# Transformer block: multi-head attention, layer normalisation and a gated feed-forward network

A Trainium2 kernel in raw Bass, and a series of changes to it. Each change is traced through the code, then its result is given.

The kernel runs 16 batches of 1024 tokens, and each batch takes 64 attention steps made of 4 head groups, 2 token halves and 8 token tiles. TensorE writes scores to PSUM banks 0 to 3, ScalarE takes the exponential, and `products` accumulates each 8-step segment in an accumulator bank that VectorE transposes and divides by the row sums. Between the steps TensorE also works through a list of ring items, which are projections for the next batch and the output projection, normalisation transposes and feed-forward of the previous one, and VectorE drains them in order. The sync engine's DMAs load inputs, pass the split queries and keys through DRAM and store results, while GPSIMD handles squares, maxima, powers and low parts. Order between the engines comes from counting semaphores such as `ring_fill`, `ring_free`, `pv_done` and `acc_free`, whose targets are computed from the batch number.

## The inputs

The reference program's inputs, by name, type and shape:

~~~text
L0_attn_x: float32 [16, 1024, 256]
L0_attn_Wq: float32 [256, 256]
L0_attn_bq: float32 [256]
L0_attn_Wk: float32 [256, 256]
L0_attn_bk: float32 [256]
L0_attn_Wv: float32 [256, 256]
L0_attn_bv: float32 [256]
L0_attn_Wo: float32 [256, 256]
L0_attn_bo: float32 [256]
L0_ffn_w_gate: int32 [768, 256]
L0_ffn_w_up: int32 [768, 256]
L0_ffn_w_down: int32 [256, 768]
~~~

## The kernel

This version passes the check below. Parts that the changes do not touch are left out, as marked.

~~~python
from contextlib import ExitStack
import concourse.bass as bass
from concourse import mybir
F32 = mybir.dt.float32
F16 = mybir.dt.float16
BF16 = mybir.dt.bfloat16
I32 = mybir.dt.int32
ALU = mybir.AluOpType
ACT = mybir.ActivationFunctionType
AX_X = mybir.AxisListType.X
RMAX = bass.bass_isa.ReduceOp.max
P = 128
BATCHES = 16
TOKENS = 1024
DIM = 256
HIDDEN = 768
HEADS = 16
HEAD_DIM = DIM // HEADS
TILES = TOKENS // P
CHUNKS = DIM // P
HCHUNKS = HIDDEN // P
HALF = 512
HALVES = TOKENS // HALF
TPH = TILES // HALVES
GROUP = 4
GROUPS = HEADS // GROUP
CHEADS = P // HEAD_DIM
VW = 2 * HEAD_DIM
VPAIR = 3 * HEAD_DIM
PAIR_HEADS = HEADS // 2
BLOCKS = HALF // VW
EPS = 1e-5
SCORE_SCALE = 1.0 / 16.0
SCORE_BOUND = 70.0
V_BOUND = 2.0 ** 16
NORM_MARGIN = 1.02
NORM_LIMIT = (SCORE_BOUND / SCORE_SCALE) ** 2
W_SCALE = 1.0 / 127.0
W_EXACT = 256.0
H_SCALE = 2.0 ** 14 / (2.0 * 256.0 * 256.0)
Q_PARTS = (0, 0, 1)
K_PARTS = (0, 1, 0)
PARTS = 2
PAIRS = GROUP // 2
ROW_TILE = 64
TOP = 2.0 ** 13
SHIFT_UNIT = 2.0 ** 15
S, U, BIAS, ESC, LIMIT, WIDE_V = 0, 1, 2, 6, 7, 8
ROWS = len(Q_PARTS) * HEAD_DIM
SHIFT_ROWS = 3
STACK = ROWS + SHIFT_ROWS
STEPS = GROUPS * HALVES * TILES
UNITS = 2 * STEPS
SEGMENTS = GROUPS * HALVES
PER_GROUP = HALVES * TILES
QK = 8
RINGS = 2
ACCS = 2
COST = {"xT": (4, 109), "x1T": (4, 109), "qk": (2, 868), "norm": (1, 216), "v": (4, 434), "out": (4, 434),
        "gate": (4, 216), "up": (4, 216), "down": (24, 108)}
PRE, POST = ("xT", "qk", "norm", "v"), ("out", "x1T", "gate", "up", "down")
def some(kind, *js):
    return [(kind, j) for j in js]
def gate_up(*gs):
    return [(kind, g) for g in gs for kind in ("gate", "up")]
FULL = (some("xT", 0, 1, 2, 3) + some("qk", 0, 1, 2, 3) + some("out", 0, 1, 2, 3) + some("qk", 4, 5)
        + some("norm", 0, 1, 2, 3) + some("x1T", 0, 1) + gate_up(0, 1, 2, 3) + some("x1T", 2, 3)
        + gate_up(4, 5, 6, 7, 8, 9, 10, 11) + some("qk", 6, 7) + some("norm", 4, 5) + some("down", 0)
        + some("norm", 6, 7) + some("down", 1, 2, 3) + some("v", 0, 1, 2, 3))
ONLY_POST = [item for item in FULL if item[0] in POST]
FIRST = (some("xT", 0, 1, 2, 3) + some("qk", *range(QK)) + some("norm", *range(QK)) + some("v", 0, 1, 2, 3))
ONLY_PRE = FIRST
def base(b):
    return len(FIRST) if isinstance(b, int) and b == 0 else len(FIRST) + len(ONLY_PRE) + len(FULL) * (b - 1)
PREPARE = 10
XMAX, XMAX_POOL, SCALE = 33, 34, 37
DECIDE, RELOAD = 55, 57
ESC_LOAD = 58
# ... lines 79 to 119 left out
    def place(self, kind, j):
        return self.items.index((kind, j))
PREPARES = [PER_GROUP * g + PREPARE for g in range(GROUPS)]
FULL_PLAN, PRE_PLAN, POST_PLAN = Plan(FULL, PREPARES), Plan(ONLY_PRE, PREPARES), Plan(ONLY_POST, PREPARES[:-1])
LOADS = 4 * len(Q_PARTS)
SHIFT_LOADS = 2 * SHIFT_ROWS
GEN_FILL = GROUP * TILES * HALVES + 1
GEN_FREE = GROUP * TILES * HALVES + 2
def build(nc, x, Wq, bq, Wk, bk, Wv, bv, Wo, bo, w_gate, w_up, w_down, out):
    ctx = ExitStack()
    with ctx:
        def sb(name, shape, dt=F32):
            return ctx.enter_context(nc.sbuf_tensor(name, shape, dt))
        def sem(name):
            return ctx.enter_context(nc.semaphore(name))
# ... lines 135 to 201 left out
        ffn16 = ffn[:, :].bitcast(F16)
        H = HCHUNKS * HALF
        hT = [[ffn16[:, (2 * s + i) * H:(2 * s + i + 1) * H].rearrange("p (c n) -> p c n", c=HCHUNKS)
               for i in range(2)] for s in range(HALVES)]
        X1 = CHUNKS * TOKENS
        x1T = [ffn16[:, 4 * H + i * X1:4 * H + (i + 1) * X1].rearrange("p (c n) -> p c n", c=CHUNKS)
               for i in range(2)]
        in_block = flipped[:, :, :].rearrange("p f (k e) -> p f k e", e=VW)
        scaled_block = scaled[:, :, :].rearrange("p f (k e) -> p f k e", e=VW)
        psum = ctx.enter_context(nc.psum_tensor("psum", [P, 8, HALF], F32))
        bank = [psum[:, i, :] for i in range(8)]
        scores = [psum[:, 2 * s:2 * s + 2, :] for s in range(2)]
        ACC, RING = 4, 4 + ACCS
        parts_dram = nc.dram_tensor("parts_dram", (BATCHES, 4, PARTS, P, TOKENS), F16, kind="Internal").ap()
        bv_spread, wo_bv_made, bo_ready = sem("bv_spread"), sem("wo_bv_made"), sem("bo_ready")
        weights_loaded, ints_loaded, biases_loaded = sem("weights_loaded"), sem("ints_loaded"), sem("biases_loaded")
        bounds_ready, bounds_reduced = sem("bounds_ready"), sem("bounds_reduced")
        xmax_ready, xmax_reduced = sem("xmax_ready"), sem("xmax_reduced")
        scale_ready = sem("scale_ready")
        wmax_ready, wmax_reduced, wide_ready = sem("wmax_ready"), sem("wmax_reduced"), sem("wide_ready")
        consts_ready = sem("consts_ready")
        pool_step, dve_step = sem("pool_step"), sem("dve_step")
        setup_fill, setup_free = sem("setup_fill"), sem("setup_free")
        x_pre_loaded, x_res_loaded, x_res_biased = sem("x_pre_loaded"), sem("x_res_loaded"), sem("x_res_biased")
        ring_fill, ring_free = sem("ring_fill"), sem("ring_free")
# ... lines 227 to 241 left out
        def _(sp):
            for n, w in enumerate((Wq, Wk, Wv, Wo)):
                sp.dma_start(w4_raw[:, n, :, :], w.rearrange("(c p) k -> p c k", p=P)).then_inc(weights_loaded, 16)
            sp.dma_start(x_pre[:, :, :], x_v[0]).then_inc(x_pre_loaded, 16)
            with nc.allow_non_contiguous_dma(reason="three bias vectors, once"):
                sp.dma_start(bqk[:, 0:2], bq.rearrange("(c p) -> p c", p=P)).then_inc(biases_loaded, 16)
                sp.dma_start(bv_col[:, :], bv.rearrange("(c p) -> p c", p=P)).then_inc(biases_loaded, 16)
                sp.dma_start(bqk[:, 2:4], bk.rearrange("(c p) -> p c", p=P)).then_inc(biases_loaded, 16)
            sp.dma_start(bo_all[:, :], bo.partition_broadcast(P)).then_inc(biases_loaded, 16)
            for dst, w in ((gate_raw, w_gate), (up_raw, w_up), (down_raw, w_down)):
                sp.dma_start(dst.bitcast(I32), w.rearrange("(c p) k -> p c k", p=P)).then_inc(ints_loaded, 16)
            def store_parts(n, idx):
                sp.wait_ge(squares_ready, QK * n + 2 * idx + 2)
                sp.dma_start(parts_dram[n, idx].rearrange("j p n -> p j n"), parts[:, idx % 2, :, :]
                             ).then_inc(parts_stored[idx % 2], 16)
            def load_stack(b, g):
                slot, c, odd = g % 2, g // 2, g % 2
                for t, (stack, which) in enumerate(((qstack, Q_PARTS), (kstack, K_PARTS))):
                    src = parts_dram[b, 2 * t + c]
                    for half in range(2):
                        at = ROW_TILE * half
                        for r, part in enumerate(which):
                            sp.dma_start(stack[at + r * HEAD_DIM:at + (r + 1) * HEAD_DIM, slot, :, :],
                                         src[part].rearrange("(h d) n -> d h n", d=HEAD_DIM)[:, odd + 2 * half::4, :]
                                         ).then_inc(stack_loaded[slot], 16)
            def load_shift(b, g):
                sp.wait_ge(shift_ready, GROUPS * b + g + 1)
                n = PAIRS * TILES
                for half in range(2):
                    for r in range(SHIFT_ROWS):
                        at = ROW_TILE * half + ROWS + r
                        sp.dma_start(kstack[at:at + 1, g % 2, :, :].rearrange("o h (t n) -> o (h t) n", t=TILES),
                                     shift_parts[n * half:n * (half + 1), r, :]).then_inc(shift_loaded, 16)
            def store_result(b):
                for s in range(2):
                    sp.wait_ge(y_ready, 4 * b + 2 * (s + 1))
                    sp.dma_start(out_v[b][:, TPH * s:TPH * (s + 1), :], x_res[:, TPH * s:TPH * (s + 1), :]
                                 ).then_inc(out_stored, 16)
            sp.wait_ge(ring_free, 4)
            sp.dma_start(x_pre[:, :, :], x_v[1]).then_inc(x_pre_loaded, 16)
            for idx in range(4):
                store_parts(0, idx)
            for s in range(2):
                sp.wait_ge(parts_stored[s], 32)
            load_stack(0, 0)
            load_shift(0, 0)
            def batch(b, first, last, ahead=2):
                if not first:
                    sp.wait_ge(scores_ready, UNITS * b)
                load_stack(b, 1)
                if not last:
                    sp.wait_ge(ring_free, base(b) + 4)
                    sp.dma_start(x_pre[:, :, :], x_v[ahead:BATCHES][b]).then_inc(x_pre_loaded, 16)
                load_shift(b, 1)
                sp.wait_ge(scores_ready, UNITS * b + 2 * PER_GROUP)
                load_stack(b, 2)
                if not last:
                    store_parts(b + 1, 0)
                    store_parts(b + 1, 1)
                load_shift(b, 2)
                sp.wait_ge(scores_ready, UNITS * b + 4 * PER_GROUP)
                load_stack(b, 3)
                load_shift(b, 3)
                if not last:
                    store_parts(b + 1, 2)
                    store_parts(b + 1, 3)
                    sp.wait_ge(scores_ready, UNITS * b + 6 * PER_GROUP)
                    for s in range(2):
                        sp.wait_ge(parts_stored[s], 32 * (b + 2))
                    load_stack(b + 1, 0)
                    load_shift(b + 1, 0)
                if first:
                    sp.dma_start(x_res[:, :, :], x_v[0]).then_inc(x_res_loaded, 16)
                else:
                    store_result(b - 1)
                    sp.wait_ge(out_stored, 32 * b)
                    sp.dma_start(x_res[:, :, :], x_v[1:BATCHES][b - 1]).then_inc(x_res_loaded, 16)
            batch(0, True, False)
            with sp.Fori(1, BATCHES - 2) as b:
                batch(b, False, False)
            batch(BATCHES - 2, False, False, ahead=1)
            batch(BATCHES - 1, False, True)
            store_result(BATCHES - 1)
            sp.wait_ge(out_stored, 32 * BATCHES)
        @block.gpsimd
        def _(pool):
            step = 0
            def then(ins):
                nonlocal step
                step += 1
                ins.then_inc(pool_step, 1)
                pool.wait_ge(pool_step, step)
            then(nc.gpsimd.memset(ident[:, :], 0.0))
# ... lines 335 to 348 left out
            def reduce_xmax(n):
                pool.wait_ge(xmax_ready, n + 1)
                nc.gpsimd.tensor_tensor(xmax_safe[:, :], xmax[:, :], margin[:, 0:1], ALU.mult)
                pool.drain()
                nc.gpsimd.partition_all_reduce(xmax_all[:, :], xmax_safe[:, :], P, RMAX).then_inc(xmax_reduced, 1)
            def square(j, n, start):
                idx, hf = j // 2, j % 2
                cols = slice(hf * HALF, (hf + 1) * HALF)
                pool.wait_ge(ring_free, start + n + 1)
                nc.gpsimd.tensor_tensor(squares[:, idx, cols], parts[:, idx % 2, 0, cols],
                                        parts[:, idx % 2, 0, cols], ALU.mult).then_inc(squares_ready, 1)
            def reduce_norms(n):
                pool.wait_ge(norm2_ready, n + 1)
                nc.gpsimd.tensor_tensor(norm2_safe[:, :], norm2[:, :], margin[:, :], ALU.mult)
                pool.drain()
                nc.gpsimd.partition_all_reduce(norm2_all[:, :], norm2_safe[:, :], P, RMAX).then_inc(norm2_reduced, 1)
            def make_rstd(j, which, b):
                tiles = slice(2 * j, 2 * j + 2)
                pool.wait_ge(stats_ready, TILES * b + 4 * which + j + 1)
                nc.gpsimd.tensor_tensor(rstd[:, tiles], vareps[:, tiles], minus_half[:, tiles], ALU.pow
                                        ).then_inc(rstd_ready, 1)
            def split_low(g, b):
                hf, hc = g // HCHUNKS, g % HCHUNKS
                pool.wait_ge(h_hi_ready, 2 * HCHUNKS * b + g + 1)
                nc.gpsimd.tensor_tensor(hT[hf][1][:, hc, :], h32[:, g % 2, :], hT[hf][0][:, hc, :], ALU.subtract
                                        ).then_inc(h_lo_ready, 1)
            def take(kind, j, n, start, post):
                if kind == "qk":
                    square(j, n, start)
                elif kind == "up":
                    split_low(j, post)
                else:
                    make_rstd(j, int(kind == "down"), post)
            def add_bias(b):
                pool.wait_ge(x_res_loaded, 16 * (b + 1))
                nc.gpsimd.tensor_tensor(x_res[:, :, :], x_res[:, :, :],
                                        bo_all[:, :].unsqueeze(1).to_broadcast([P, TILES, DIM]), ALU.add
                                        ).then_inc(x_res_biased, 1)
            def batch(b, first, last):
                plan = PRE_PLAN if first else POST_PLAN if last else FULL_PLAN
                for k, places in enumerate(plan.pool):
                    for kind, j, n in places:
                        take(kind, j, n, base(b), b - 1)
                    if k == XMAX_POOL and not last:
                        reduce_xmax(b + 2)
                    if k == DECIDE and not last:
                        reduce_norms(b + 1)
                add_bias(b)
# ... lines 397 to 412 left out
        def _(act):
            score_scale = [act.alloc_register("act_scale_even"), act.alloc_register("act_scale_odd")]
            def load_scale(par):
                act.reg_load(score_scale[par], scales[0:1, par, ESC:ESC + 1].bitcast(I32))
            def hi(j, n, start, pre, par, fresh=False):
                idx, hf = j // 2, j % 2
                act.wait_ge(ring_fill, start + n + 1)
                if hf == 0 and not (fresh and idx < 2):
                    act.wait_ge(parts_stored[idx % 2], 32 * pre + 16 * (idx // 2))
                nc.scalar.activation(parts[:, idx % 2, 0, hf * HALF:(hf + 1) * HALF], bank[RING + n % RINGS],
                                     ACT.Identity, bias=scales[:, par, BIAS + idx:BIAS + idx + 1]
                                     ).then_inc(hi_ready, 1)
            def tanh(plan, g, n, start):
                act.wait_ge(ring_fill, start + n + 1)
                if g >= 2:
                    act.wait_ge(ring_free, start + plan.place("up", g - 2) + 1)
                nc.scalar.activation(tanh_out[:, g % 2, :], bank[RING + n % RINGS], ACT.Tanh, scale=0.5 * W_SCALE
                                     ).then_inc(tanh_ready, 1)
            def h_hi(g, n, start):
                act.wait_ge(ring_free, start + n + 1)
                nc.scalar.activation(hT[g // HCHUNKS][0][:, g % HCHUNKS, :], h32[:, g % 2, :], ACT.Copy
                                     ).then_inc(h_hi_ready, 1)
            def batch(b, par, first, last):
                plan = PRE_PLAN if first else POST_PLAN if last else FULL_PLAN
                def extras(k):
                    for kind, j, n in plan.act[k]:
                        if kind == "qk":
                            hi(j, n, base(b), b + 1, 1 - par)
                        elif kind == "gate":
                            tanh(plan, j, n, base(b))
                        else:
                            h_hi(j, n, base(b))
                for k in range(STEPS):
                    for pr in range(2):
                        act.wait_ge(scores_ready, UNITS * b + 2 * k + pr + 1)
                        if pr == 0 and (k >= 2 or not first):
                            act.wait_ge(pv_done, STEPS * b + k - 1)
                        nc.scalar.activation(probs[:, k % 2, 2 * pr:2 * pr + 2, :], scores[pr], ACT.Exp,
                                             scale=score_scale[par]).then_inc(probs_ready, 1)
                    extras(k)
                    if k == ESC_LOAD and not last:
                        load_scale(1 - par)
                for k in range(STEPS, len(plan.act)):
                    extras(k)
# ... lines 457 to 472 left out
        def _(dve):
            steps = 0
            def then(ins):
                nonlocal steps
                steps += 1
                ins.then_inc(dve_step, 1)
                dve.wait_ge(dve_step, steps)
            nc.vector.memset(qstack[:, :, :, :], SHIFT_UNIT).then_inc(consts_ready, 1)
            then(nc.vector.memset(rowmax[:, :], 0.0))
            for f, t in enumerate((WoT, WqT, WkT, WvT)):
                dve.wait_ge(setup_fill, f + 1)
                nc.vector.tensor_copy(t[:, :, :].rearrange("p c n -> p (c n)"), bank[f]).then_inc(setup_free, 1)
            dve.wait_ge(setup_free, 4)
            nc.vector.tensor_reduce(bounds[:, 2:3], WvT[:, :, :].rearrange("p c n -> p (c n)"), AX_X, ALU.max,
# ... lines 487 to 493 left out
            for c in range(CHUNKS):
                ins = nc.vector.tensor_scalar(bv_wide[:, c * P:(c + 1) * P], ident[:, :], 0.0, bv_col[:, c:c + 1],
                                              ALU.mult, ALU.add)
            ins.then_inc(bv_spread, 1)
            dve.wait_ge(wo_bv_made, 1)
            nc.vector.tensor_tensor(bo_all[:, :], bank[ACC][:, 0:DIM], bo_all[:, :], ALU.add).then_inc(bo_ready, 1)
            dve.wait_ge(bounds_reduced, 1)
            then(nc.vector.tensor_scalar(bound_slope[:, 0:1], bounds_all[:, 0:1], NORM_MARGIN / TOP, 1e-25, ALU.mult,
# ... lines 502 to 504 left out
            def find_xmax(n):
                dve.wait_ge(x_pre_loaded, 16 * (n + 1))
                nc.vector.tensor_reduce(xmax[:, :], x_pre[:, :, :].rearrange("p t d -> p (t d)"), AX_X, ALU.max,
                                        apply_absolute_value=True).then_inc(xmax_ready, 1)
# ... lines 509 to 524 left out
            def drain_item(kind, j, n, start, pre, post, par):
                o = bank[RING + n % RINGS]
                scale = scales[:, par, :]
                if kind == "qk":
# ... lines 529 to 531 left out
                    nc.vector.scalar_tensor_tensor(out=parts[:, idx % 2, 1, cols], in0=o,
                                                   scalar=scale[:, BIAS + idx:BIAS + idx + 1],
                                                   in1=parts[:, idx % 2, 0, cols], op0=ALU.add, op1=ALU.subtract
                                                   ).then_inc(ring_free, 1)
                    return
                if kind == "gate":
                    dve.wait_ge(tanh_ready, 2 * HCHUNKS * post + j + 1)
                    gated = tanh_out[:, j % 2, :]
                    nc.vector.scalar_tensor_tensor(out=gated, in0=gated, scalar=1.0, in1=o, op0=ALU.add, op1=ALU.mult
                                                   ).then_inc(ring_free, 1)
                    return
                dve.wait_ge(ring_fill, start + n + 1)
                if kind == "xT":
                    hf, c = j // 2, j % 2
                    nc.vector.tensor_scalar(xT[:, c, hf * HALF:(hf + 1) * HALF], o, scale[:, S:S + 1], None, ALU.mult
                                            ).then_inc(ring_free, 1)
                elif kind == "norm":
                    nc.vector.tensor_reduce(norms[:, j:j + 1], o, AX_X, ALU.max).then_inc(ring_free, 1)
                    if j == QK - 1:
                        dve.drain()
                        nc.vector.tensor_reduce(norm2[:, 0:2], norms[:, :].rearrange("p (t j) -> p t j", t=2), AX_X,
                                                ALU.max).then_inc(norm2_ready, 1)
                elif kind == "v":
                    vt = v[:, par, 2 * j:2 * j + 2, :, :].rearrange("p t r (e d) -> p (t r) e d", d=HEAD_DIM)
                    nc.vector.tensor_scalar(vt[:, :, 0::2, :], o.rearrange("p (r e d) -> p r e d", e=2, d=HEAD_DIM),
                                            scale[:, U:U + 1], None, ALU.mult).then_inc(ring_free, 1)
                elif kind == "out":
                    if j == 0:
                        dve.wait_ge(x_res_biased, post + 1)
                    tiles = x_res[:, 2 * j:2 * j + 2, :].rearrange("p t d -> p (t d)")
                    nc.vector.tensor_tensor(tiles, o, tiles, ALU.add).then_inc(ring_free, 1)
                    find_stats(j)
                elif kind == "down":
                    tiles = x_res[:, 2 * j:2 * j + 2, :].rearrange("p t d -> p (t d)")
                    nc.vector.scalar_tensor_tensor(out=tiles, in0=o, scalar=down_scale[:, 0:1], in1=tiles, op0=ALU.mult,
                                                   op1=ALU.add).then_inc(ring_free, 1)
                    find_stats(j)
                elif kind == "x1T":
                    hf, c = j // 2, j % 2
                    cols = slice(hf * HALF, (hf + 1) * HALF)
                    nc.vector.tensor_copy(x1T[0][:, c, cols], o)
                    dve.drain()
                    nc.vector.tensor_tensor(x1T[1][:, c, cols], o, x1T[0][:, c, cols], ALU.subtract
                                            ).then_inc(ring_free, 1)
                elif kind == "up":
                    dve.wait_ge(ring_free, start + n)
                    if j >= 2:
                        dve.wait_ge(h_lo_ready, 2 * HCHUNKS * post + j - 1)
                    nc.vector.scalar_tensor_tensor(out=h32[:, j % 2, :], in0=tanh_out[:, j % 2, :],
                                                   scalar=h_scale[:, 0:1], in1=o, op0=ALU.mult, op1=ALU.mult
                                                   ).then_inc(ring_free, 1)
            def find_stats(j):
                dve.drain()
                for i in range(2):
                    nc.vector.bn_stats(stats[:, 2 * j + i, :], x_res[:, 2 * j + i, :])
                dve.drain()
                for i in range(2):
                    nc.vector.bn_aggr(meanvar[:, 2 * j + i, :], stats[:, 2 * j + i, :])
                dve.drain()
                tiles = slice(2 * j, 2 * j + 2)
                nc.vector.tensor_scalar(vareps[:, tiles], meanvar[:, tiles, 1], EPS, None, ALU.add
                                        ).then_inc(stats_ready, 1)
            def normalise(j, which, b, done):
                dve.wait_ge(rstd_ready, TILES * b + 4 * which + j + 1)
                for t in (2 * j, 2 * j + 1):
                    ins = nc.vector.tensor_scalar(x_res[:, t, :], x_res[:, t, :], meanvar[:, t, 0:1], rstd[:, t:t + 1],
                                                  ALU.subtract, ALU.mult)
                ins.then_inc(done, 1)
            def decide(b, scale):
                dve.wait_ge(norm2_reduced, b + 1)
                nc.vector.tensor_scalar(over[:, :], norm2_all[:, 0:1], norm2_all[:, 1:2],
                                        scale[:, LIMIT:LIMIT + 1], ALU.mult, ALU.is_ge)
                dve.drain()
                nc.vector.tensor_tensor(flag[:, :], over[:, :], scale[:, WIDE_V:WIDE_V + 1], ALU.max
                                        ).then_inc(flag_ready, 1)
            general = dve.alloc_register("dve_general")
            def prepare_shift(n, at, first=False):
                o = bank[RING + at % RINGS]
                with dve.If_eq(general, 1):
                    dve.sem_inc(gen_free, 1)
                    with dve.Fori(0, GROUP) as h:
                        for w in range(TILES * HALVES):
                            dve.wait_ge(gen_fill, GEN_FILL * n + TILES * HALVES * h + w + 1)
                            nc.vector.tensor_reduce(halfmax[:, bass.ds(TILES * HALVES * h + w, 1)], o,
                                                    AX_X, ALU.max).then_inc(gen_free, 1)
                    dve.drain()
                    nc.vector.tensor_reduce(rowmax[:, 0:GROUP * TILES],
                                            halfmax[:, :].rearrange("p (n f) -> p n f", f=HALVES), AX_X, ALU.max
                                            ).then_inc(gen_free, 1)
                    R = GROUP * TILES
                    dve.wait_ge(gen_fill, GEN_FILL * (n + 1))
                    nc.vector.tensor_scalar(shift[0:R, 0, :], o[0:R, 0:P], -1.0 / SHIFT_UNIT, None, ALU.mult)
                    dve.drain()
                    if not first:
                        dve.wait_ge(shift_loaded, 16 * SHIFT_LOADS * n)
                    nc.vector.tensor_copy(shift_parts[:, 0, :], shift[0:R, 0, :])
                    dve.drain()
                    nc.vector.tensor_tensor(shift[0:R, 1, :], shift[0:R, 0, :], shift_parts[:, 0, :], ALU.subtract)
                    dve.drain()
                    nc.vector.tensor_copy(shift_parts[:, 1, :], shift[0:R, 1, :])
                    dve.drain()
                    nc.vector.tensor_tensor(shift_parts[:, 2, :], shift[0:R, 1, :], shift_parts[:, 1, :],
                                            ALU.subtract).then_inc(shift_ready, 1)
                with dve.Else():
                    dve.sem_inc(gen_free, GEN_FREE)
                    if not first:
                        dve.wait_ge(shift_loaded, 16 * SHIFT_LOADS * n)
                    nc.vector.memset(shift_parts[:, :, :], 0.0).then_inc(shift_ready, 1)
            def take_segment(b, s):
                g, hf = s // HALVES, s % HALVES
                c, odd = g // 2, g % 2
                at, sums = odd * HEAD_DIM, (1 - odd) * HEAD_DIM
                dve.wait_ge(pv_done, STEPS * b + TILES * (s + 1))
                nc.vector.transpose(flipped[:, hf, :], bank[ACC + s % ACCS]).then_inc(acc_free, 1)
                dve.drain()
                nc.vector.reciprocal(inv[:, hf, :], in_block[:, hf, :, sums])
                dve.drain()
                nc.vector.tensor_tensor(scaled_block[:, hf, :, at:at + HEAD_DIM], in_block[:, hf, :, at:at + HEAD_DIM],
                                        inv[:, hf, :].unsqueeze(2).to_broadcast([P, BLOCKS, HEAD_DIM]), ALU.mult)
                if odd:
                    dve.drain()
                    nc.vector.transpose(outT[:, c, hf * HALF:(hf + 1) * HALF], scaled[:, hf, :]).then_inc(out_ready, 1)
            def batch(b, par, first, last):
                plan = PRE_PLAN if first else POST_PLAN if last else FULL_PLAN
                for k, places in enumerate(plan.dve):
                    for kind, j, n in places:
                        if kind == "shift":
                            prepare_shift(GROUPS * b + j + 1, plan.unstarted[PER_GROUP * j + PREPARE])
                        elif kind == "x1":
                            normalise(j, 0, b - 1, x1_ready)
                        elif kind == "y":
                            normalise(j, 1, b - 1, y_ready)
                        else:
                            drain_item(kind, j, n, base(b), b + 1, b - 1, 1 - par)
                    if k % TILES == 0 and k < STEPS and (k or not first):
                        if k:
                            take_segment(b, k // TILES - 1)
                        else:
                            take_segment(b - 1, SEGMENTS - 1)
                    if k == XMAX and not last:
                        find_xmax(b + 2)
                    if k == SCALE and not last:
                        find_scale(b + 2, scales[:, par, :])
                    if k == DECIDE and not last:
                        decide(b + 1, scales[:, 1 - par, :])
                        dve.wait_ge(flag_ready, b + 2)
                        nc.vector.tensor_copy(over[:, :], norm2_all[:, 0:1])
                    if k == RELOAD and not last:
                        dve.reg_load(general, flag[0:1, 0:1])
            def tail(b):
                take_segment(b, SEGMENTS - 1)
                start = base(b) + len(ONLY_POST)
                for n, (kind, j) in enumerate(ONLY_POST):
                    drain_item(kind, j, n, start, None, b, 0)
                    if kind in ("out", "down") and j:
                        normalise(j - 1, int(kind == "down"), b, x1_ready if kind == "out" else y_ready)
                    if kind in ("out", "down") and j == 3:
                        normalise(3, int(kind == "down"), b, x1_ready if kind == "out" else y_ready)
# ... lines 690 to 715 left out
            def take_weights(w_parts):
                f = 4
                for t in (gateT, upT, downT):
                    for i in range(3):
                        cols = slice(i * HALF, (i + 1) * HALF)
                        dve.wait_ge(setup_fill, f + 1)
                        ins = nc.vector.tensor_copy(t[:, 0, cols], bank[f % 4])
                        if w_parts == 3:
                            dve.drain()
                            nc.vector.tensor_tensor(w_rest, bank[f % 4], t[:, 0, cols], ALU.subtract)
                            dve.drain()
                            nc.vector.tensor_copy(t[:, 1, cols], w_rest)
                            dve.drain()
                            ins = nc.vector.tensor_tensor(t[:, 2, cols], w_rest, t[:, 1, cols], ALU.subtract)
                        ins.then_inc(setup_free, 1)
                        f += 1
            with dve.If_eq(wide_weights, 1):
                take_weights(3)
            with dve.Else():
                take_weights(1)
            batch(0, 0, True, False)
            with dve.Fori(1, BATCHES - 1, 2) as b:
                batch(b, 1, False, False)
                batch(b + 1, 0, False, False)
            batch(BATCHES - 1, 1, False, True)
            tail(BATCHES - 1)
        @block.tensor
        def _(pe):
            def mm(o, lhsT, rhs, start, stop):
                return nc.tensor.matmul(o, lhsT, rhs, start=start, stop=stop)
            def flip(o, src):
                return nc.tensor.transpose(o, src, ident[:, :])
            pe.wait_ge(consts_ready, 4)
            pe.wait_ge(weights_loaded, 16 * 4)
# ... lines 750 to 756 left out
            def flip_weights(f):
                if f >= 4:
                    pe.wait_ge(setup_free, f - 3)
                for i in range(4):
                    ins = flip(bank[f % 4][:, i * P:(i + 1) * P], tiles[4 * f + i])
                ins.then_inc(setup_fill, 1)
            for f in range(4):
                flip_weights(f)
            pe.wait_ge(setup_free, 4)
            pe.wait_ge(bv_spread, 1)
            for c in range(CHUNKS):
                ins = mm(bank[ACC][:, 0:DIM], bv_wide[:, c * P:(c + 1) * P], WoT[:, c, :],
                         c == 0, c == CHUNKS - 1)
            ins.then_inc(wo_bv_made, 1)
            general = pe.alloc_register("pe_general")
            wide_weights = pe.alloc_register("pe_wide")
            def do_item(plan, n, lo, hi, start, pre, post, w_parts, fresh=False):
# ... lines 774 to 776 left out
                if lo == 0 and not (fresh and n < RINGS):
                    pe.wait_ge(ring_free, start + n - RINGS + 1)
                if kind in ("xT", "x1T"):
                    hf, c = j // 2, j % 2
# ... lines 781 to 787 left out
                elif kind == "qk":
                    idx, hf = j // 2, j % 2
                    w, c = (WqT, WkT)[idx // 2], idx % 2
                    if j < 2 and lo == 0:
                        pe.wait_ge(ring_free, start + plan.place("xT", 2 * hf + 1) + 1)
                    for k in range(lo, hi):
                        ins = mm(o, w[:, k, c * P:(c + 1) * P], xT[:, k, hf * HALF:(hf + 1) * HALF],
# ... lines 795 to 810 left out
                elif kind in ("gate", "up"):
                    w = gateT if kind == "gate" else upT
                    hf, hc = j // HCHUNKS, j % HCHUNKS
                    if kind == "gate" and hc == 0 and lo == 0:
                        pe.wait_ge(ring_free, start + plan.place("x1T", 2 * hf + 1) + 1)
                    for m in range(lo, hi):
                        k, i = m // 2, m % 2
# ... lines 818 to 821 left out
                elif kind == "down":
                    hf = j // 2
                    if j % 2 == 0 and lo == 0:
                        pe.wait_ge(h_lo_ready, 2 * HCHUNKS * post + HCHUNKS * (hf + 1))
                    each = count // 2
                    for m in range(lo, hi):
# ... lines 828 to 833 left out
                if hi == count:
                    ins.then_inc(ring_fill, 1)
            def stack_here(b, g):
                pe.wait_ge(stack_loaded[g % 2], 16 * LOADS * (2 * b + g // 2 + 1))
            def prepare_shift(n, b, g, at, free):
                slot = g % 2
                o = bank[RING + at % RINGS]
                with pe.If_eq(general, 1):
                    stack_here(b, g)
                    pe.wait_ge(ring_free, free)
                    for m in range(GROUP):
                        row, pr = ROW_TILE * (m // PAIRS), m % PAIRS
                        for w in range(TILES * HALVES):
                            t, hf = w // HALVES, w % HALVES
                            pe.wait_ge(gen_free, GEN_FREE * n + TILES * HALVES * m + w + 1)
                            mm(o, kstack[row:row + ROWS, slot, pr, t * P:(t + 1) * P],
                               qstack[row:row + ROWS, slot, pr, hf * HALF:(hf + 1) * HALF], True, True
                               ).then_inc(gen_fill, 1)
                    pe.wait_ge(gen_free, GEN_FREE * (n + 1))
                    flip(o[:, 0:P], rowmax[:, :]).then_inc(gen_fill, 1)
                    pe.wait_ge(shift_ready, n + 1)
                with pe.Else():
                    pe.sem_inc(gen_fill, GEN_FILL)
            def score(b, k, first):
                g, hf, t = k // PER_GROUP, k // TILES % HALVES, k % TILES
                if k % PER_GROUP == 0:
                    stack_here(b, g)
                    pe.wait_ge(shift_loaded, 16 * SHIFT_LOADS * (GROUPS * b + g + 1))
                for pr in range(2):
                    if k or not first:
                        pe.wait_ge(probs_ready, UNITS * b + 2 * k + pr - 1)
                    for half in range(2):
                        at = ROW_TILE * half
                        ins = mm(scores[pr][:, half, :], qstack[at:at + STACK, g % 2, pr, t * P:(t + 1) * P],
                                 kstack[at:at + STACK, g % 2, pr, hf * HALF:(hf + 1) * HALF], True, True)
                    ins.then_inc(scores_ready, 1)
            def products(b, par, k, first):
                g, t = k // PER_GROUP, k % TILES
                pe.wait_ge(probs_ready, UNITS * b + 2 * k + 2)
                if k == 0:
                    pe.wait_ge(ring_free, base(b))
                if t == 0 and (k >= ACCS * TILES or not first):
                    pe.wait_ge(acc_free, SEGMENTS * b + k // TILES - ACCS + 1)
                for h in range(GROUP):
                    at = (g % 2) * HEAD_DIM
                    ins = mm(bank[ACC + k // TILES % ACCS][VW * h:VW * (h + 1), :], v[:, par, t, (g // 2) * GROUP + h, at:at + VW],
                             probs[:, k % 2, h, :], t == 0, t == TILES - 1)
                ins.then_inc(pv_done, 1)
            def batch(b, par, first, last, w_parts):
                plan = PRE_PLAN if first else POST_PLAN if last else FULL_PLAN
                for k in range(STEPS):
                    if k == RELOAD and not last:
                        pe.wait_ge(flag_ready, b + 2)
                    score(b, k, first)
                    if k == RELOAD and not last:
                        pe.reg_load(general, flag[0:1, 0:1])
                    if k:
                        products(b, par, k - 1, first)
                    elif not first:
                        products(b - 1, 1 - par, STEPS - 1, False)
                    if k in plan.unstarted:
                        g, at = k // PER_GROUP, plan.unstarted[k]
                        nb = b if g < GROUPS - 1 else b + 1
                        prepare_shift(GROUPS * b + g + 1, nb, (g + 1) % GROUPS, at, base(b) + at - RINGS + 1)
                    for n, lo, hi in plan.pieces[k]:
                        do_item(plan, n, lo, hi, base(b), b + 1, b - 1, w_parts)
            def everything(w_parts):
                batch(0, 0, True, False, w_parts)
                with pe.Fori(1, BATCHES - 1, 2) as b:
                    batch(b, 1, False, False, w_parts)
                    batch(b + 1, 0, False, False, w_parts)
                batch(BATCHES - 1, 1, False, True, w_parts)
                products(BATCHES - 1, 1, STEPS - 1, False)
                for n in range(len(ONLY_POST)):
                    do_item(POST_PLAN, n, 0, COST[ONLY_POST[n][0]][0], base(BATCHES - 1) + len(ONLY_POST), None,
                            BATCHES - 1, w_parts)
            for n in range(len(FIRST)):
                do_item(PRE_PLAN, n, 0, COST[FIRST[n][0]][0], 0, 0, None, 1, True)
            pe.wait_ge(flag_ready, 1)
            pe.reg_load(general, flag[0:1, 0:1])
            prepare_shift(0, 0, 0, 0, len(FIRST))
# ... lines 915 to 924 left out
_INS = ["L0_attn_x", "L0_attn_Wq", "L0_attn_bq", "L0_attn_Wk", "L0_attn_bk", "L0_attn_Wv", "L0_attn_bv",
        "L0_attn_Wo", "L0_attn_bo", "L0_ffn_w_gate", "L0_ffn_w_up", "L0_ffn_w_down"]
def kernel(**inputs):
# ... lines 928 to 933 left out
    for name in _INS:
        a = _np.ascontiguousarray(inputs[name])
        arrays[f"in_{name}"] = a
        args.append(nc.dram_tensor(f"in_{name}", a.shape, _mybir.dt.from_np(a.dtype), kind="ExternalInput").ap())
    args.append(nc.dram_tensor("out_0", (BATCHES, TOKENS, DIM), _mybir.dt.float32, kind="ExternalOutput").ap())
# ... lines 939 to 942 left out
~~~

## The check

Each version is built for the chip and then run in the instruction-level simulator with its race detector on. The run must end, and the outputs must be finite and agree with the reference within bounds. A version can fail by a data race (a PSUM bank conflict among them), a semaphore race, a deadlock, NaN or inf, wrong values, a read of memory that it has not written, or a refusal by the build. The simulator fills memory that was never written with NaN and refuses most reads of bytes that still belong to an earlier tile.

## Change 1, to the kernel above

This one passes the check and is taken as given; some later changes start from it.

~~~diff
--- before.py
+++ after.py
@@ -211,7 +211,7 @@
         psum = ctx.enter_context(nc.psum_tensor("psum", [P, 8, HALF], F32))
         bank = [psum[:, i, :] for i in range(8)]
         scores = [psum[:, 2 * s:2 * s + 2, :] for s in range(2)]
-        ACC, RING = 4, 4 + ACCS
+        ACC, RING = 4, 5
         parts_dram = nc.dram_tensor("parts_dram", (BATCHES, 4, PARTS, P, TOKENS), F16, kind="Internal").ap()
         bv_spread, wo_bv_made, bo_ready = sem("bv_spread"), sem("wo_bv_made"), sem("bo_ready")
         weights_loaded, ints_loaded, biases_loaded = sem("weights_loaded"), sem("ints_loaded"), sem("biases_loaded")
@@ -642,7 +642,7 @@
                 c, odd = g // 2, g % 2
                 at, sums = odd * HEAD_DIM, (1 - odd) * HEAD_DIM
                 dve.wait_ge(pv_done, STEPS * b + TILES * (s + 1))
-                nc.vector.transpose(flipped[:, hf, :], bank[ACC + s % ACCS]).then_inc(acc_free, 1)
+                nc.vector.transpose(flipped[:, hf, :], bank[ACC]).then_inc(acc_free, 1)
                 dve.drain()
                 nc.vector.reciprocal(inv[:, hf, :], in_block[:, hf, :, sums])
                 dve.drain()
@@ -872,11 +872,11 @@
                 pe.wait_ge(probs_ready, UNITS * b + 2 * k + 2)
                 if k == 0:
                     pe.wait_ge(ring_free, base(b))
-                if t == 0 and (k >= ACCS * TILES or not first):
-                    pe.wait_ge(acc_free, SEGMENTS * b + k // TILES - ACCS + 1)
+                if t == 0 and (k or not first):
+                    pe.wait_ge(acc_free, SEGMENTS * b + k // TILES)
                 for h in range(GROUP):
                     at = (g % 2) * HEAD_DIM
-                    ins = mm(bank[ACC + k // TILES % ACCS][VW * h:VW * (h + 1), :], v[:, par, t, (g // 2) * GROUP + h, at:at + VW],
+                    ins = mm(bank[ACC][VW * h:VW * (h + 1), :], v[:, par, t, (g // 2) * GROUP + h, at:at + VW],
                              probs[:, k % 2, h, :], t == 0, t == TILES - 1)
                 ins.then_inc(pv_done, 1)
             def batch(b, par, first, last, w_parts):
~~~

## Change 2, to the kernel above

~~~diff
--- before.py
+++ after.py
@@ -211,7 +211,7 @@
         psum = ctx.enter_context(nc.psum_tensor("psum", [P, 8, HALF], F32))
         bank = [psum[:, i, :] for i in range(8)]
         scores = [psum[:, 2 * s:2 * s + 2, :] for s in range(2)]
-        ACC, RING = 4, 4 + ACCS
+        ACC, RING = 4, 5
         parts_dram = nc.dram_tensor("parts_dram", (BATCHES, 4, PARTS, P, TOKENS), F16, kind="Internal").ap()
         bv_spread, wo_bv_made, bo_ready = sem("bv_spread"), sem("wo_bv_made"), sem("bo_ready")
         weights_loaded, ints_loaded, biases_loaded = sem("weights_loaded"), sem("ints_loaded"), sem("biases_loaded")
@@ -292,19 +292,28 @@
                 if not last:
                     sp.wait_ge(ring_free, base(b) + 4)
                     sp.dma_start(x_pre[:, :, :], x_v[ahead:BATCHES][b]).then_inc(x_pre_loaded, 16)
+                if not first and not last:
+                    store_parts(b + 1, 0)
+                    store_parts(b + 1, 1)
                 load_shift(b, 1)
+                if first:
+                    store_parts(b + 1, 0)
                 sp.wait_ge(scores_ready, UNITS * b + 2 * PER_GROUP)
                 load_stack(b, 2)
-                if not last:
-                    store_parts(b + 1, 0)
+                if first:
                     store_parts(b + 1, 1)
+                elif not last:
+                    store_parts(b + 1, 2)
+                    store_parts(b + 1, 3)
                 load_shift(b, 2)
                 sp.wait_ge(scores_ready, UNITS * b + 4 * PER_GROUP)
                 load_stack(b, 3)
+                if first:
+                    store_parts(b + 1, 2)
                 load_shift(b, 3)
+                if first:
+                    store_parts(b + 1, 3)
                 if not last:
-                    store_parts(b + 1, 2)
-                    store_parts(b + 1, 3)
                     sp.wait_ge(scores_ready, UNITS * b + 6 * PER_GROUP)
                     for s in range(2):
                         sp.wait_ge(parts_stored[s], 32 * (b + 2))
~~~

The change starts the ring at bank 5 with `ACCS` still 2, and moves the `store_parts` calls to other points of the sync queue's `batch`. Two things are to be checked: whether the banks `products` accumulates in are disjoint from those the ring items use, and whether each moved `store_parts` can get its `squares_ready` count without work that depends on a later `load_shift`.

`products` accumulates in `bank[ACC + k // TILES % ACCS]`, which is bank 4 for even segments and bank 5 for odd ones. Ring items use `bank[RING + n % RINGS]`, now bank 5 for even `n` and bank 6 for odd. In batch 0 `qk` 0 is item n = 4, so `hi` reads bank 5 after `act.wait_ge(ring_fill, start + n + 1)`, a count of 24 + 5 = 29. That wait covers TensorE only through the last matmul of item 4. Segment 1 opens at k = 8 with a start matmul into bank 5. It waits for a `probs_ready` of 18, and its `acc_free` wait is skipped because k is below 16 in the first batch. Neither wait mentions the ring, so TensorE writes partitions 0 to 31 of bank 5 unordered with ScalarE's read, and over the projection.

On the sync queue, `store_parts(b + 1, 3)` now precedes `load_shift(b, 2)`, which `score` needs at k = 32, although `qk` 7 is item 47 of 60. That path requires `not first`, so the clash in batch 0 comes earlier.

Verdict: it fails with a data race.

Result: the version failed with a data race.

~~~text
PsumBankConflict: PSUM bank conflict (core 0): Activation READ(psum) and the earlier PE WRITE(psum) both use PSUM bank 5, partitions 0-31, and nothing orders them: the earlier instruction is PE instruction #201 and engine Activation is only synchronized with PE instructions through #200. Two engines may not access one 2048-byte PSUM bank within the same 32-partition quadrant at the same time, reads included and whether or not their bytes overlap (here partitions 0-31 on PE and 0-127 on Activation): the bank is one single-ported RAM per partition and the hardware does not arbitrate. On trn2 the NEFF runs to completion and NRT reports TRAINIUM_NC_ERROR_TYPE_PSUM_COLLISION (NRT_EXEC_COMPLETED_WITH_ERR, code 1004), a colliding read can return corrupted data and a colliding Activation or DVE write is mostly dropped; measured for every pairing of a PE write, an Activation read or write and a DVE read or write in one block, clean across quadrants and across banks. Order the two with a semaphore wait, or put them on different banks. (neuron-cc's scheduler fences such pairs, in a pass concourse does not run; Tile serializes the accesses to each PSUM bank.)
[cut]
~~~

## Change 3, on top of change 1

~~~diff
--- before.py
+++ after.py
@@ -54,8 +54,7 @@
 SEGMENTS = GROUPS * HALVES
 PER_GROUP = HALVES * TILES
 QK = 8
-RINGS = 2
-ACCS = 2
+RINGS = 3
 COST = {"xT": (4, 109), "x1T": (4, 109), "qk": (2, 868), "norm": (1, 216), "v": (4, 434), "out": (4, 434),
         "gate": (4, 216), "up": (4, 216), "down": (24, 108)}
 PRE, POST = ("xT", "qk", "norm", "v"), ("out", "x1T", "gate", "up", "down")
@@ -310,12 +309,10 @@
                         sp.wait_ge(parts_stored[s], 32 * (b + 2))
                     load_stack(b + 1, 0)
                     load_shift(b + 1, 0)
-                if first:
-                    sp.dma_start(x_res[:, :, :], x_v[0]).then_inc(x_res_loaded, 16)
-                else:
+                if not first:
                     store_result(b - 1)
                     sp.wait_ge(out_stored, 32 * b)
-                    sp.dma_start(x_res[:, :, :], x_v[1:BATCHES][b - 1]).then_inc(x_res_loaded, 16)
+                sp.dma_start(x_res[:, :, :], x_v[b]).then_inc(x_res_loaded, 16)
             batch(0, True, False)
             with sp.Fori(1, BATCHES - 2) as b:
                 batch(b, False, False)
@@ -574,7 +571,6 @@
                     nc.vector.tensor_tensor(x1T[1][:, c, cols], o, x1T[0][:, c, cols], ALU.subtract
                                             ).then_inc(ring_free, 1)
                 elif kind == "up":
-                    dve.wait_ge(ring_free, start + n)
                     if j >= 2:
                         dve.wait_ge(h_lo_ready, 2 * HCHUNKS * post + j - 1)
                     nc.vector.scalar_tensor_tensor(out=h32[:, j % 2, :], in0=tanh_out[:, j % 2, :],
@@ -606,7 +602,7 @@
                                         ).then_inc(flag_ready, 1)
             general = dve.alloc_register("dve_general")
             def prepare_shift(n, at, first=False):
-                o = bank[RING + at % RINGS]
+                o = bank[RING + at % 3]
                 with dve.If_eq(general, 1):
                     dve.sem_inc(gen_free, 1)
                     with dve.Fori(0, GROUP) as h:
~~~

The change makes the ring three banks deep, drops `ACCS`, loads `x_res` from `x_v[b]`, writes `% 3` in VectorE's `prepare_shift`, and removes the `ring_free` wait from the `up` item. Two things are to be checked: whether the `gate` item's write of `tanh_out` is complete before the `up` item reads it, and whether `do_item`'s `ring_free` wait covers each bank's previous item across batches.

`FULL` lists each `gate` directly before its `up`: `gate` 0 is item 20 and `up` 0 is item 21. On VectorE the `gate` item rewrites `tanh_out[:, 0, :]` in place and increments `ring_free`; the `up` item then reads that slot. The deleted line waited for start + 21, a count that includes item 20. What remains is the `ring_fill` wait for start + 22. TensorE's `do_item` reached that fill after a `ring_free` of start + 21 - 3 + 1 = start + 19 and, at `gate` 0, one of start + 20, which cover items 0 to 19 only. The `h_lo_ready` wait applies only from j = 2.

Both instructions are on VectorE, but the Trainium skill's page "VectorE: DVE Perf Modes" says its pipeline flush does not make a same-engine read after write safe. The read of `tanh_out` is unordered with the write.

The ring itself holds: the lists have 24, 24, 60 and 36 items, all multiples of 3, so start + n - 2 always covers the bank's previous item. `at % 3` equals `at % RINGS`, and `x_v[b]` names the same row.

Verdict: it fails with a data race.

Result: the version failed with a data race.

~~~text
RaceCondition: Single-core race (core 0)
READ(tanh_out) without proper synchronization with prior op WRITE(tanh_out) which is DVE instruction #203, but this READ is only synchronized with DVE instructions through #202.
Prior Instruction I-5139 : DVE TensorScalarPtr wait:S[tanh_ready]>=R[DVE_tmp_5136] out=[dt.float32@tanh_out_set:[[1024, 128], [1, 512]]] in=[dt.float32@tanh_out_set:[[1024, 128], [1, 512]], 1, dt.float32@psum_set+3584:[[4096, 128], [1, 512]]] op0=AluOpType.add reverse0=False op1=AluOpType.mult reverse1=False apply_transpose=False is_tensor_scalar_addr=False is_scalar_tensor_tensor=True is_tensor_tensor_scan=False negate_second_output=False  update:S[ring_free]++1
[cut]
~~~

## Change 4, on top of change 1

~~~diff
--- before.py
+++ after.py
@@ -54,8 +54,7 @@
 SEGMENTS = GROUPS * HALVES
 PER_GROUP = HALVES * TILES
 QK = 8
-RINGS = 2
-ACCS = 2
+RINGS = 3
 COST = {"xT": (4, 109), "x1T": (4, 109), "qk": (2, 868), "norm": (1, 216), "v": (4, 434), "out": (4, 434),
         "gate": (4, 216), "up": (4, 216), "down": (24, 108)}
 PRE, POST = ("xT", "qk", "norm", "v"), ("out", "x1T", "gate", "up", "down")
~~~

The change sets `RINGS` to 3, so that ring items rotate over banks 5, 6 and 7, and deletes the constant `ACCS`. Two things are to be checked: whether `do_item`'s `ring_free` wait names the item that last held the same bank, across batch boundaries too, and whether the two-slot buffers `tanh_out`, `h32` and `parts` stay guarded when TensorE runs one item further ahead.

Each branch of `drain_item` adds 1 to `ring_free`. `do_item` waits on `start + n - RINGS + 1`, now start + n - 2, which covers item n - 3, the last holder of bank `RING + n % RINGS`: 5, 6 or 7. `n` restarts in each batch, but `FIRST` and `ONLY_PRE` have 24 items, `FULL` 60 and `ONLY_POST` 36. All are multiples of 3, so the rotation continues across boundaries. `ACC` is bank 4, named without `ACCS` in `products` and `take_segment`.

`tanh` with g >= 2 waits until `up` g - 2 is drained. For g below 2 its `ring_fill` stands behind a `ring_free` of at least start + 4, past the previous batch's items. `up` with j >= 2 waits on `h_lo_ready` for piece j - 2 before reusing its `h32` slot; for j below 2, the earlier `down` items already waited for all 12 pieces. The wait for start + n orders `gate` before `up`. `hi` waits on `parts_stored` for `32 * pre + 16 * (idx // 2)` before reusing a slot of `parts`. Every slot stays guarded.

Verdict: it passes the check.

Result: the version passed the check.
